# A change to a kernel

A Trainium2 kernel in raw Bass. Each change is traced through the code before it is run; then its result is given, and at the end why.

## The inputs

The reference program's inputs, by name, type and shape:

~~~text
x: float32 [16, 256, 256]
ctx_768: float32 [16, 120, 192]
mask_BxS_bf1: bool [16, 256]
mask_BxS2_bf1: bool [16, 120]
L0_xattn_Wq: float32 [256, 512]
L0_xattn_Wk: float32 [192, 512]
L0_xattn_Wv: float32 [192, 512]
L0_xattn_Wo: float32 [512, 256]
L0_xattn_bo: float32 [256]
L0_ffn_weight: float32 [256, 256]
L0_ffn_bias: float32 [256]
L1_xattn_w_q: float32 [256, 256]
L1_xattn_b_q: float32 [256]
L1_xattn_w_k: float32 [192, 256]
L1_xattn_b_k: float32 [256]
L1_xattn_w_v: float32 [192, 256]
L1_xattn_b_v: float32 [256]
L1_xattn_w_o: float32 [256, 256]
L1_xattn_b_o: float32 [256]
L1_ffn_gate_w: float32 [16, 256]
L1_ffn_expert_w: float32 [16, 256, 256]
L1_ffn_expert_b: float32 [16, 256]
L2_xattn_Wq: float32 [256, 1024]
L2_xattn_Wk: float32 [192, 1024]
L2_xattn_Wv: float32 [192, 1024]
L2_xattn_Wout: float32 [1024, 256]
L2_xattn_bout: float32 [256]
L2_ffn_ternary_weight: int32 [256, 256]
L2_ffn_bias: float32 [256]
L2_ffn_act_scale: float32 []
L3_xattn_Wq: float32 [256, 128]
L3_xattn_Wk: float32 [192, 128]
L3_xattn_Wv: float32 [192, 256]
L3_xattn_W_film_in: float32 [256, 512]
L3_xattn_b_film_in: float32 [512]
L3_xattn_W_film_out: float32 [256, 512]
L3_xattn_b_film_out: float32 [512]
L3_xattn_g_norm_in: float32 [256]
L3_xattn_b_norm_in: float32 [256]
L3_xattn_g_norm_out: float32 [256]
L3_xattn_b_norm_out: float32 [256]
L3_xattn_g_ffn: float32 [256]
L3_xattn_b_ffn: float32 [256]
L3_xattn_W1: float32 [256, 1024]
L3_xattn_b1: float32 [1024]
L3_xattn_W2: float32 [1024, 256]
L3_xattn_b2: float32 [256]
L3_xattn_log_dt: float32 [256]
L3_xattn_A_re: float32 [256, 64]
L3_xattn_A_im: float32 [256, 64]
L3_xattn_C_re: float32 [256, 64]
L3_xattn_C_im: float32 [256, 64]
L3_xattn_D_skip: float32 [256]
L3_xattn_mod_gate: float32 []
L3_ffn_Wr: float32 [8, 256]
L3_ffn_Wqkv: float32 [8, 256, 384]
L3_ffn_Wo: float32 [8, 128, 256]
~~~

## The kernel

This version passes the check below. Parts that the changes do not touch are left out, as marked.

~~~python
from contextlib import ExitStack
import numpy as np
import concourse.bass as bass
from concourse import mybir
F32 = mybir.dt.float32
BF16 = mybir.dt.bfloat16
F32R = mybir.dt.float32r
I32 = mybir.dt.int32
U32 = mybir.dt.uint32
U8 = mybir.dt.uint8
ALU = mybir.AluOpType
ACT = mybir.ActivationFunctionType
AX = mybir.AxisListType
P = 128
B, S, D = 16, 256, 256
NCTX, DC = 120, 192
LANES = S // P
TILES = B * LANES
DK = D // P
CP = DC // 2
# ... lines 21 to 24 left out
        self.sem, self.base = sem, 0
    def count(self, n):
        return self.base + n + 1
class Chain:
    def __init__(self, eng, sem):
        self.eng, self.sem, self.n = eng, sem, 0
    def restart(self):
        if self.n:
            self.eng.sem_clear(self.sem)
        self.n = 0
    def restart_always(self):
        self.eng.sem_clear(self.sem)
        self.n = 0
    def link(self, instruction):
        self.n += 1
        instruction.then_inc(self.sem, 1)
        self.eng.wait_ge(self.sem, self.n)
# ... lines 42 to 49 left out
class Whole:
    def __init__(self, nc, io, ctx):
        self.nc, self.io = nc, io
        self.x_res = ctx.enter_context(nc.sbuf_tensor("x_res", [P, TILES + 1, D], F32))
        self.ident = ctx.enter_context(nc.sbuf_tensor("ident", [P, P], F32))
        self.ident16 = ctx.enter_context(nc.sbuf_tensor("ident16", [P, P], BF16))
        self.ones = ctx.enter_context(nc.sbuf_tensor("ones", [P, P], F32))
# ... lines 57 to 59 left out
        self.mean_var = ctx.enter_context(nc.sbuf_tensor("mean_var", [P, LANES, 2], F32))
        self.rstd = ctx.enter_context(nc.sbuf_tensor("rstd", [P, LANES], F32))
        self.psum = ctx.enter_context(nc.psum_tensor("psum", [P, 8, 512], F32))
# ... lines 63 to 69 left out
    def lane(self, s):
        return self.psum[:, 4 * s:4 * s + 4, :]
    def advance(self, **events):
        for name, n in events.items():
            self.counters[name].base += n
LOOKED_BACK = ("x_updated", "kv_ready", "exped", "attn_ready", "gated_used", "prob_t_psum", "prob_t_ready",
               "prob_t_ready2", "film_out_ready", "xn_kept", "xn_t_psum", "gather_psum", "gather_kept", "rope_kept")
def load_x(nc, w):
    loaded = w.counter("inputs_loaded")
    for name in LOOKED_BACK:
        w.counter(name).base = 1
    with nc.Block() as block:
        @block.sync
        def _(sp):
# ... lines 84 to 90 left out
            sp.dma_start(w.ident[:, :], w.io["ident"]).then_inc(loaded.sem, 16)
            sp.wait_ge(loaded.sem, 16 * 5)
        @block.vector
        def _(dve):
            dve.memset(w.ones[:, :], 1.0)
            dve.memset(w.x_res[:, TILES, :], 0.0)
# ... lines 97 to 99 left out
            dve.tensor_copy(w.ident16[:, :], w.ident[:, :])
    loaded.base += 16 * 5
def store_x(nc, w, out):
    stored = w.counter("output_stored")
    with nc.Block() as block:
        @block.sync
        def _(sp):
            out_tiles = out.rearrange("b (l p) d -> p (b l) d", p=P)
            step = TILES // 4
            for c in range(4):
                sp.dma_start(out_tiles[:, c * step:(c + 1) * step, :],
                             w.x_res[:, c * step:(c + 1) * step, :]).then_inc(stored.sem, 16)
            sp.wait_ge(stored.sem, 16 * 4)
def layernorm_stats(dve, w, chain, u, s):
    chain.link(dve.bn_stats(w.stats[:, s, :], w.x_res[:, u, :]))
    dve.bn_aggr(w.mean_var[:, s, :], w.stats[:, s, :]).then_inc(w.counter("stats_ready").sem, 1)
def layernorm_rstd(pool, w, chain, u, s):
    pool.wait_ge(w.counter("stats_ready").sem, w.counter("stats_ready").count(u))
    chain.link(pool.tensor_tensor(w.rstd[:, s:s + 1], w.mean_var[:, s, 1:2], w.eps[:, 0:1], ALU.add))
    pool.tensor_tensor(w.rstd[:, s:s + 1], w.rstd[:, s:s + 1], w.neg_half[:, 0:1],
                       ALU.pow).then_inc(w.counter("rstd_ready").sem, 1)
def layernorm_apply(dve, w, xn, u, s):
    dve.wait_ge(w.counter("rstd_ready").sem, w.counter("rstd_ready").count(u))
    return dve.tensor_scalar(xn, w.x_res[:, u, :], w.mean_var[:, s, 0:1], w.rstd[:, s:s + 1],
                             ALU.subtract, ALU.mult)
def transpose_tile(pe, w, xn, bank, ident):
    for k in range(DK):
        last = pe.transpose(bank[:, k * P:(k + 1) * P], xn[:, k * P:(k + 1) * P], ident)
    return last
def attention_stage(tag, heads, dim, q_w, k_w, v_w, o_w, o_b, q_b=None, k_b=None, v_b=None):
    pad = max(dim, 32)
    inner = heads * pad
    parts = inner // P
    per = P // pad
    scale = float(dim) ** -0.5
    def stage(nc, w, ctx):
        io = w.io
        def sb(name, shape, dt=F32):
            return ctx.enter_context(nc.sbuf_tensor(f"{tag}_{name}", shape, dt))
        wq = sb("wq", [P, DK, inner])
# ... lines 140 to 161 stand in the diff
        loaded = w.counter("weights_loaded")
        loads = []
        if padded:
            for k in range(DK):
                loads.append((wq[:, k, :].rearrange("p (h e) -> p h e", e=pad)[:, :, 0:dim],
                              io[q_w][k * P:(k + 1) * P, :].rearrange("p (h e) -> p h e", e=dim)))
            for k in range(2):
                for dst, src in ((wk, io[k_w]), (wv, io[v_w])):
                    loads.append((dst[:, k, :].rearrange("p (h e) -> p h e", e=pad)[:, :, 0:dim],
                                  src[k * CP:(k + 1) * CP, :].rearrange("p (h e) -> p h e", e=dim)))
            for r in range(per):
                loads.append((wo[r * pad:r * pad + dim, :, :],
                              io[o_w].rearrange("(k r e) n -> r e k n", r=per, e=dim)[r]))
        else:
            loads.append((wq[:, :, :], io[q_w].rearrange("(k p) n -> p k n", p=P)))
            loads.append((wk[:, :, :], io[k_w].rearrange("(k p) n -> p k n", p=CP)))
            loads.append((wv[:, :, :], io[v_w].rearrange("(k p) n -> p k n", p=CP)))
            loads.append((wo[:, :, :], io[o_w].rearrange("(k p) n -> p k n", p=P)))
        if biased:
            for r in range(per):
# ... lines 182 to 203 stand in the diff
                if padded:
                    sp.wait_ge(cleared.sem, cleared.count(0))
                for dst, src in loads:
                    sp.dma_start(dst, src).then_inc(loaded.sem, 16)
                sp.wait_ge(loaded.sem, all_loaded)
            @block.gpsimd
            def _(pool):
                chain = Chain(pool, w.chains["pool"])
                if padded:
                    for t in (wq, wk, wv, wo):
                        pool.memset(t[:, :, :], 0.0)
                    for t in (bq, bk):
# ... lines 216 to 378 stand in the diff
    def stage(nc, w, ctx):
        io = w.io
        def sb(name, shape, dt=F32):
            return ctx.enter_context(nc.sbuf_tensor(f"{tag}_{name}", shape, dt))
        w_t = sb("w_t", [P, DK, D], BF16)
        w_scale = sb("w_scale", [P, D])
        bias = sb("bias", [P, D])
        prepare(nc, w, sb, w_t, w_scale, bias)
        xn = sb("xn", [P, LANES, D])
        x_scale = sb("x_scale", [P, LANES])
        x_inv = sb("x_inv", [P, LANES])
        x_q = sb("x_q", [P, LANES, D], BF16)
        x_qt = sb("x_qt", [P, LANES, DK, P], BF16)
        x_bias = sb("x_bias", [P, LANES, D])
        scaled = sb("scaled", [P, LANES, D])
        sig = w.counter
        xn_ready, xn_t_psum, xn_t_ready = sig("xn_ready"), sig("xn_t_psum"), sig("xn_t_ready")
        out_psum, x_updated, x_biased = sig("out_psum"), sig("x_updated"), sig("x_biased")
        with nc.Block() as block:
            @block.gpsimd
            def _(pool):
                chain = Chain(pool, w.chains["pool"])
                with pool.Fori(0, B) as i:
                    for s in range(LANES):
                        layernorm_rstd(pool, w, chain, i * LANES + s, s)
                    chain.restart()
                    for s in range(LANES):
                        u = i * LANES + s
                        pool.wait_ge(x_updated.sem, x_updated.count(i * LANES - 1))
                        pool.tensor_tensor(x_bias[:, s, :], w.x_res[:, u, :], bias[:, :],
                                           ALU.add).then_inc(x_biased.sem, 1)
            @block.vector
            def _(dve):
                chain = Chain(dve, w.chains["dve"])
                with dve.Fori(0, B) as i:
                    for s in range(LANES):
                        layernorm_stats(dve, w, chain, i * LANES + s, s)
                    for s in range(LANES):
                        u = i * LANES + s
                        chain.link(layernorm_apply(dve, w, xn[:, s, :], u, s))
                        if per_token:
                            chain.link(dve.tensor_reduce(x_scale[:, s:s + 1], xn[:, s, :], AX.X, ALU.max,
# ... lines 421 to 423 left out
                            chain.link(dve.reciprocal(x_inv[:, s:s + 1], x_scale[:, s:s + 1]))
# ... lines 425 to 432 left out
                        dve.tensor_scalar(x_q[:, s, :], xn[:, s, :], 127.0, None,
                                          ALU.min).then_inc(xn_ready.sem, 1)
                    for s in range(LANES):
                        u = i * LANES + s
                        dve.wait_ge(out_psum.sem, out_psum.count(u))
# ... lines 438 to 447 left out
                        dve.engine_nop().then_inc(x_updated.sem, 1)
                    chain.restart()
            @block.scalar
            def _(act):
                with act.Fori(0, B) as i:
                    for s in range(LANES):
                        u = i * LANES + s
                        act.wait_ge(xn_t_psum.sem, xn_t_psum.count(u))
                        act.activation(x_qt[:, s, :, :],
                                       w.lane(s)[:, 0, 0:P].bitcast(BF16).rearrange("p (k t) -> p k t", t=P),
                                       ACT.Copy).then_inc(xn_t_ready.sem, 1)
            @block.tensor
            def _(pe):
                with pe.Fori(0, B) as i:
                    for s in range(LANES):
                        pe.wait_ge(xn_ready.sem, xn_ready.count(i * LANES + s))
                        transpose_tile(pe, w, x_q[:, s, :], w.lane(s)[:, 0, 0:P].bitcast(BF16),
                                       w.ident16[:, :]).then_inc(xn_t_psum.sem, 1)
                    for s in range(LANES):
                        u = i * LANES + s
                        pe.wait_ge(xn_t_ready.sem, xn_t_ready.count(u))
# ... lines 469 to 471 left out
                        last.then_inc(out_psum.sem, 1)
# ... lines 473 to 476 left out
def prepare_int8(nc, w, sb, w_t, w_scale, bias):
# ... lines 478 to 484 left out
    with nc.Block() as block:
        @block.sync
        def _(sp):
            sp.dma_start(weight[:, :, :], w.io["L0_ffn_weight"].rearrange("(m p) n -> p m n", p=P)
                         ).then_inc(loaded.sem, 16)
            sp.dma_start(bias[:, :], w.io["L0_ffn_bias"].partition_broadcast(P)).then_inc(loaded.sem, 16)
            sp.wait_ge(loaded.sem, all_loaded)
        @block.vector
        def _(dve):
# ... lines 494 to 506 left out
            dve.engine_nop().then_inc(quantised.sem, 1)
# ... lines 508 to 524 left out
    loaded.base = all_loaded
    w.advance(w_quantised=1, w_turned=1)
def prepare_ternary(nc, w, sb, w_t, w_scale, bias):
# ... lines 528 to 530 left out
    with nc.Block() as block:
        @block.sync
        def _(sp):
            sp.dma_start(weight[:, :, :], w.io["ternary_t"].rearrange("(k p) n -> p k n", p=P)
                         ).then_inc(loaded.sem, 16)
            sp.dma_start(bias[:, :], w.io["L2_ffn_bias"].partition_broadcast(P)).then_inc(loaded.sem, 16)
            sp.dma_start(w_scale[:, 0:1], w.io["act_scale"].partition_broadcast(P)).then_inc(loaded.sem, 16)
# ... lines 538 to 546 left out
    loaded.base = all_loaded
EXPERTS = 16
PAIRS = EXPERTS // 2
def experts_stage(nc, w, ctx):
    io = w.io
    def sb(name, shape, dt=F32):
        return ctx.enter_context(nc.sbuf_tensor(f"moe_{name}", shape, dt))
# ... lines 554 to 560 left out
    ones_r = sb("ones_r", [2, P], F32R)
    is_low = sb("is_low", [2, 1])
    iota = sb("iota", [P, EXPERTS])
    xn = sb("xn", [P, LANES, D])
    xn_t = sb("xn_t", [P, LANES, DK, P])
    xn_high = sb("xn_high", [P, LANES, DK, P], F32R)
    xn_low = sb("xn_low", [P, LANES, DK, P], F32R)
    top = sb("top", [P, LANES])
    e = sb("e", [P, LANES, EXPERTS])
    total = sb("total", [P, LANES])
# ... lines 571 to 579 left out
    sig = w.counter
# ... lines 581 to 585 left out
    xn_ready, xn_t_psum, xn_t_ready = sig("xn_ready"), sig("xn_t_psum"), sig("xn_t_ready")
    parts_ready = sig("xn_parts_ready")
    gate_psum, shifted, exped = sig("scores_psum"), sig("shifted"), sig("exped")
# ... lines 589 to 591 left out
    with nc.Block() as block:
        @block.sync
        def _(sp):
            sp.dma_start(gate[:, :, :], io["gate_t"].rearrange("(k p) e -> p k e", p=P)).then_inc(loaded.sem, 16)
            sp.dma_start(iota[:, :], io["iota"][0:EXPERTS].partition_broadcast(P)).then_inc(loaded.sem, 16)
# ... lines 597 to 605 left out
        def _(pool):
            chain = Chain(pool, w.chains["pool"])
            def prepare(u, s):
                layernorm_rstd(pool, w, chain, u, s)
                pool.wait_ge(xn_t_ready.sem, xn_t_ready.count(u))
                pool.tensor_tensor(xn_low[:, s, :, :], xn_t[:, s, :, :], xn_high[:, s, :, :].bitcast(F32),
                                   ALU.subtract).then_inc(parts_ready.sem, 1)
# ... lines 613 to 619 left out
        def _(dve):
            chain = Chain(dve, w.chains["dve"])
            dve.wait_ge(loaded.sem, few_loaded)
            def shift(u, s):
# ... lines 624 to 626 left out
                dve.tensor_scalar(e[:, s, :], logits, top[:, s:s + 1], None, ALU.subtract
                                  ).then_inc(shifted.sem, 1)
            def pick_two(u, s):
                dve.wait_ge(exped.sem, exped.count(u))
# ... lines 631 to 656 left out
            layernorm_apply(dve, w, xn[:, 0, :], 0, 0).then_inc(xn_ready.sem, 1)
# ... lines 658 to 665 left out
            with dve.Fori(0, B) as i:
                chain.restart_always()
                for s in range(LANES):
                    u = i * LANES + s
                    for p in range(PAIRS):
# ... lines 671 to 673 left out
                        if p == NORM_AT:
                            layernorm_apply(dve, w, xn[:, 1 - s, :], u + 1, 1 - s).then_inc(xn_ready.sem, 1)
# ... lines 676 to 719 left out
        def _(pe):
            def normalised(u, s):
# ... lines 722 to 755 left out
    loaded.base = few_loaded
# ... lines 757 to 759 left out
    w.advance(expert_psum=TILES * PAIRS, gated_ready=TILES * PAIRS, gated_used=TILES * PAIRS,
              we_high_ready=CUTS, we_low_ready=CUTS, expert_bias_ready=1)
def global_attention_stage(nc, w, ctx):
    heads, dim = 8, 128
    inner = heads * dim
# ... lines 765 to 767 left out
    TURN = 4
    NORM_AT, TURN_AT, QUERY_AT = 2, 3, 5
    io = w.io
    def sb(name, shape, dt=F32):
        return ctx.enter_context(nc.sbuf_tensor(f"global_{name}", shape, dt))
    KEYS = B * NCTX
    KT = KEYS // P
    k_t = sb("k_t", [P, heads, KEYS])
    v = sb("v", [P, KT, inner])
    sig = w.counter
    loaded, projected, copied = sig("weights_loaded"), sig("kv_ready"), sig("kv_copied")
    with ExitStack() as once, nc.Block() as block:
        wk = once.enter_context(nc.sbuf_tensor("global_wk", [CP, 2, inner], F32))
        wv = once.enter_context(nc.sbuf_tensor("global_wv", [CP, 2, inner], F32))
        ctx_t = once.enter_context(nc.sbuf_tensor("global_ctx_t", [CP, 2, KEYS], F32))
# ... lines 783 to 821 left out
    loaded.base = all_loaded
    w.advance(kv_ready=len(groups), kv_copied=(len(groups) + 1) // 2, kv_copied2=len(groups) // 2)
    wq = sb("wq", [P, DK, inner])
    wo = sb("wo", [P, heads, D])
    xn = sb("xn", [P, D])
    xn_t = sb("xn_t", [P, DK, P])
    q_t = sb("q_t", [P, heads, P])
    top = sb("top", [P, chunks])
    bias = sb("bias", [P, 2])
    part_sum = sb("part_sum", [P, heads, chunks])
    inverse = sb("inverse", [P, 2])
    prob = sb("prob", [P, 2, KEYS])
    prob_t = sb("prob_t", [P, 2, TURN, P])
    attn_t = sb("attn_t", [P, 2, P])
    all_loaded = loaded.base + 32
    turns = [list(range(t * TURN, min((t + 1) * TURN, KT))) for t in range(chunks)]
    xn_ready, xn_t_psum, xn_t_ready = sig("xn_ready"), sig("xn_t_psum"), sig("xn_t_ready")
    q_psum, q_ready = sig("q_psum"), sig("q_ready")
    scores_psum, bias_ready, exped = sig("scores_psum"), sig("shifted"), sig("exped")
    prob_t_psum, even_ready, odd_ready = sig("prob_t_psum"), sig("prob_t_ready"), sig("prob_t_ready2")
    attn_psum, attn_ready = sig("attn_psum"), sig("attn_ready")
    out_psum, x_updated = sig("out_psum"), sig("x_updated")
    with nc.Block() as block:
# ... lines 845 to 857 left out
        def _(dve):
            chain = Chain(dve, w.chains["dve"])
            dve.wait_ge(loaded.sem, all_loaded)
            def maximum(n, h):
                for c in range(chunks):
                    dve.wait_ge(scores_psum.sem, scores_psum.count(n * chunks + c))
                    ins = dve.tensor_reduce(top[:, c:c + 1], w.psum[:, c, 0:chunk], AX.X, ALU.max)
# ... lines 865 to 868 left out
            def turn(n, t):
                dve.wait_ge(prob_t_psum.sem, prob_t_psum.count(n * chunks + t))
                size = len(turns[t])
                dve.tensor_copy(prob_t[:, t % 2, 0:size, :],
                                w.psum[:, 4 + t % 2, 0:size * P].rearrange("p (k t) -> p k t", t=P)
                                ).then_inc((odd_ready if t % 2 else even_ready).sem, 1)
# ... lines 875 to 915 left out
        def _(act):
            act.wait_ge(loaded.sem, all_loaded)
            def exponential(n, h):
                act.wait_ge(bias_ready.sem, bias_ready.count(n))
                for c in range(chunks):
                    act.activation(prob[:, h % 2, c * chunk:(c + 1) * chunk], w.psum[:, c, 0:chunk], ACT.Exp,
                                   bias=bias[:, h % 2:h % 2 + 1], scale=scale,
                                   accum_out=part_sum[:, h % heads, c:c + 1]).then_inc(exped.sem, 1)
            def normalised(u):
# ... lines 925 to 941 left out
        def _(pe):
            pe.wait_ge(loaded.sem, all_loaded)
            def scores(n, h, first=False):
# ... lines 945 to 949 left out
            def turn(n, h, t):
                if t == 0:
                    pe.wait_ge(exped.sem, exped.count(n * chunks + chunks - 1))
                ready = odd_ready if t % 2 else even_ready
                pe.wait_ge(ready.sem, ready.count(n * 2 + t // 2 - 1))
                for j, kt in enumerate(turns[t]):
                    last = pe.transpose(w.psum[:, 4 + t % 2, j * P:(j + 1) * P],
                                        prob[:, h % 2, kt * P:(kt + 1) * P], w.ident[:, :])
                last.then_inc(prob_t_psum.sem, 1)
# ... lines 959 to 974 left out
            def normalised(u):
# ... lines 976 to 1019 left out
    loaded.base = all_loaded
    n_heads = TILES * heads
    w.advance(**{name: TILES + 1 for name in ("stats_ready", "rstd_ready", "xn_ready", "xn_t_psum", "xn_t_ready")})
    w.advance(q_psum=2 * TILES + 2, q_ready=2 * TILES + 2, shifted=n_heads + 1)
    w.advance(scores_psum=(n_heads + 1) * chunks, exped=(n_heads + 1) * chunks)
    w.advance(**{name: n_heads for name in ("attn_psum", "attn_ready", "out_psum", "x_updated")})
    w.advance(prob_t_psum=n_heads * chunks, prob_t_ready=n_heads * 2, prob_t_ready2=n_heads * 2)
# ... lines 1027 to 1039 left out
FREQ = 2 * S
GROUP = P // SEQ_A
TWO_PI = 6.283185
def spectral_kernel(nc, w, ctx):
    io = w.io
    def keep(name, shape):
        return ctx.enter_context(nc.sbuf_tensor(f"ssm_{name}", shape, F32))
    by_cos, by_sin, by_last = (keep(n, [P, DK, D]) for n in ("by_cos", "by_sin", "by_last"))
    sig = w.counter
# ... lines 1049 to 1052 left out
    with ExitStack() as once, nc.Block() as block:
        def sb(name, shape):
            return once.enter_context(nc.sbuf_tensor(f"ssm_{name}", shape, F32))
# ... lines 1056 to 1059 left out
        r, turn, tan, cos, sin, half = (sb(n, [P, D]) for n in ("r", "turn", "tan", "cos", "sin", "half"))
# ... lines 1061 to 1082 left out
        def _(act):
# ... lines 1084 to 1091 left out
            for n, t in enumerate((sin, cos, half)):
                ins = act.activation(t[:, :], angle[:, n, :], ACT.Sin, scale=TWO_PI)
# ... lines 1094 to 1188 left out
    loaded.base = all_loaded
    gathered.base += 16 * GROUP
    w.advance(ssm_dve=4, ssm_act=7, states_made=1, lag_psum=1, lag_copied=1, spectra_psum=1)
    return by_cos, by_sin, by_last
def selective_stage(nc, w, ctx):
    heads, dim, top_k = 4, 32, 32
# ... lines 1195 to 1197 left out
    io = w.io
    by_cos, by_sin, by_last = spectral_kernel(nc, w, ctx)
    def sb(name, shape, dt=F32):
        return ctx.enter_context(nc.sbuf_tensor(f"sel_{name}", shape, dt))
    wq = sb("wq", [P, DK, heads * dim])
    wk = sb("wk", [CP, 2, heads * dim])
    wv = sb("wv", [CP, 2, D])
# ... lines 1205 to 1208 left out
    is_low = sb("is_low", [2, 1])
    ones_r = sb("ones_r", [2, P], F32R)
    rows = {n: sb(n, [P, D]) for n in ("g_norm_in", "b_norm_in", "g_ffn", "b_ffn", "g_norm_out", "b_norm_out",
# ... lines 1212 to 1222 left out
    ctx_t = sb("ctx_t", [CP, 2, B, NCTX])
    ctx_b = sb("ctx_b", [CP, 2, NCTX])
    k_t = sb("k_t", [P, NCTX])
    v = sb("v", [NCTX, D])
    xl_t = sb("xl_t", [P, DK, LANES, P])
    q_t = sb("q_t", [P, LANES, P])
    score = sb("score", [P, heads, LANES, NCTX])
    rest = sb("rest", [P, heads, LANES, NCTX])
    top = sb("top", [P, heads, LANES])
    best = sb("best", [P, heads, LANES, 8])
    total = sb("total", [P, heads, LANES])
# ... lines 1234 to 1250 left out
    sig = w.counter
    loaded = sig("weights_loaded")
    film_b_ready, spec_ready = sig("film_b_ready"), sig("spec_ready")
    loads = [(wq[:, :, :], io["L3_xattn_Wq"].rearrange("(k p) n -> p k n", p=P)),
# ... lines 1255 to 1307 left out
    with nc.allow_non_contiguous_dma(reason="biases by partition"), nc.Block() as block:
# ... lines 1309 to 1320 left out
                    pool.tensor_copy(ctx_b[:, :, :], ctx_t[:, :, i, :]).then_inc(c_["ctx_copied"].sem, 1)
# ... lines 1322 to 1345 left out
        def _(dve):
# ... lines 1347 to 1359 left out
            def stats(half, i, which, x):
                st, mean_var, _ = norms[half]
                for s in range(LANES):
                    ins = dve.bn_stats(st[:, s, :], x(s))
# ... lines 1364 to 1386 left out
                    dve.tensor_copy(v[:, :], w.psum[0:NCTX, 0, P:P + D]).then_inc(c_["kv_copied"].sem, 1)
# ... lines 1388 to 1390 left out
                        "p (l t) -> p l t", t=P)).then_inc(c_["q_ready"].sem, 1)
# ... lines 1392 to 1414 left out
                    dve.engine_nop().then_inc(c_["shifted"].sem, 1)
# ... lines 1416 to 1475 left out
                    dve.tensor_tensor(tiles, tiles, y[:, :, :], ALU.add).then_inc(c_["x_updated"].sem, 1)
# ... lines 1477 to 1491 left out
                                   scale=scale).then_inc(c_["exped"].sem, 1)
# ... lines 1493 to 1534 left out
                    last.then_inc(c_["kv_ready"].sem, 1)
# ... lines 1536 to 1547 left out
                    last.then_inc(c_["q_psum"].sem, 1)
# ... lines 1549 to 1556 left out
                    last.then_inc(c_["scores_psum"].sem, 1)
# ... lines 1558 to 1621 left out
    loaded.base = all_loaded
    w.advance(**{name: B for name in once})
    w.advance(film_b_ready=1, spec_ready=2 * B, film_out_ready=B, hid_psum=4 * B, hid_ready=4 * B, stats_a=2 * B, rstd_a=2 * B, stats_b=2 * B,
              rstd_b=2 * B)
def chosen_attention_stage(nc, w, ctx):
# ... lines 1627 to 1629 left out
    GROUPS = 2
    io = w.io
    N = B * slots
    def sb(name, shape, dt=F32):
        return ctx.enter_context(nc.sbuf_tensor(f"cho_{name}", shape, dt))
# ... lines 1635 to 1639 left out
    wo = sb("wo", [P, experts, D])
# ... lines 1641 to 1650 left out
    xn = sb("xn", [P, LANES, D])
    xn_t = sb("xn_t", [P, LANES, DK, P])
# ... lines 1653 to 1656 left out
    sig = w.counter
    loaded = sig("weights_loaded")
    loads = [(wr[:, :, :], io["wr_t"].rearrange("(k p) e -> p k e", p=P))]
# ... lines 1660 to 1666 left out
    xn_ready, xn_t_psum, xn_t_ready = sig("xn_ready"), sig("xn_t_psum"), sig("xn_t_ready")
    gate_psum, exped = sig("scores_psum"), sig("exped")
# ... lines 1669 to 1758 left out
    loaded.base = all_loaded
    w.advance(choice_step=3, choice_turned=3)
# ... lines 1761 to 1805 left out
    w.advance(xn_kept=B, hot_ready=TILES, gather_psum=B, gather_kept=2 * B, rope_kept=2 * B)
# ... lines 1807 to 1852 left out
    w.advance(qkv_psum=experts, half_swapped=2 * experts, qkv_kept=experts, v_kept=experts)
    q_b = sb("q_b", [P, experts, slots])
    v_b = sb("v_b", [P, experts, slots])
    masked = sb("masked", [P, GROUPS, P])
    top = sb("top", [P, GROUPS])
    total = sb("total", [P, GROUPS])
    prob_t = sb("prob_t", [P, GROUPS, P])
# ... lines 1860 to 1863 left out
    staged, scores_psum, shifted = sig("staged"), sig("scores_psum"), sig("shifted")
    prob_t_psum, prob_t_ready = sig("prob_t_psum"), sig("prob_t_ready")
    attn_psum, attn_ready, put_psum, put_ready = (sig(n) for n in ("attn_psum", "attn_ready", "put_psum",
                                                                  "put_ready"))
    hot_t_psum, hot_t_ready, out_psum, x_updated = (sig(n) for n in ("hot_t_psum", "hot_t_ready", "out_psum",
                                                                    "x_updated"))
    inverse_ready = sig("inverse_ready")
# ... lines 1871 to 1973 left out
    w.advance(staged=B)
# ... lines 1975 to 1990 left out
    turn = 2.0 * np.pi / FREQ
# ... lines 1992 to 1995 left out
    last = np.cos(np.pi * t)
# ... lines 1997 to 2049 left out
    arrays, io = {}, {}
    for name, a in lay_out(inputs).items():
        arrays[f"in_{name}"] = a
        io[name] = nc.dram_tensor(f"in_{name}", a.shape, mybir.dt.from_np(a.dtype), kind="ExternalInput").ap()
# ... lines 2054 to 2057 left out
~~~

## The check

Each version is built for the chip and then run in the instruction-level simulator with its race detector on. The run must end, and the outputs must be finite and agree with the reference within bounds. A version can fail by a data race, a semaphore race, a deadlock, NaN or inf, wrong values, a read of memory that it has not written, or a refusal by the build. The simulator fills memory that was never written with NaN and refuses most reads of bytes that still belong to an earlier tile.

## Change 1, to the kernel above

~~~diff
--- before.py
+++ after.py
@@ -140,22 +140,28 @@
         wk = sb("wk", [CP, 2, inner])
         wv = sb("wv", [CP, 2, inner])
         wo = sb("wo", [P, parts, D])
-        bo = sb("bo", [1, D])
+        bo = sb("bo", [2, D])
+        bo_high = sb("bo_high", [2, D], F32R)
+        bo_parts = sb("bo_parts", [2, D], F32R)
+        bv_high = sb("bv_high", [2, inner], F32R)
+        bv_parts = sb("bv_parts", [2, inner], F32R)
+        is_low = sb("is_low", [2, 1])
+        ones_r = sb("ones_r", [2, P], F32R)
         ctx_t = sb("ctx_t", [CP, 2, B, NCTX])
         ctx_b = sb("ctx_b", [CP, 2, NCTX])
         bq = sb("bq", [P, parts])
         bk = sb("bk", [P, parts])
-        bv = sb("bv", [1, inner])
+        bv = sb("bv", [2, inner])
         k_t = sb("k_t", [P, parts, NCTX])
         v = sb("v", [NCTX, inner])
         xn = sb("xn", [P, LANES, D])
-        xn_t = sb("xn_t", [P, LANES, DK, P])
-        q_t = sb("q_t", [P, LANES, parts, P])
-        top = sb("top", [P, LANES, per, parts])
-        total = sb("total", [P, LANES, per, parts])
+        xn_t = sb("xn_t", [P, DK, P])
+        q_t = sb("q_t", [P, parts, P])
+        top = sb("top", [P, per, parts])
+        total = sb("total", [P, per, parts])
         prob = sb("prob", [P, LANES, per, parts, NCTX])
-        prob_t = sb("prob_t", [NCTX, LANES, per, parts, P])
-        attn_t = sb("attn_t", [P, LANES, parts, P])
+        prob_t = sb("prob_t", [NCTX, per, parts, P])
+        attn_t = sb("attn_t", [P, parts, P])
         padded = pad != dim
         biased = q_b is not None
         cleared = w.counter("weights_cleared")
@@ -182,22 +188,33 @@
                 for dst, src in ((bq, io[q_b]), (bk, io[k_b])):
                     loads.append((dst[r * pad:r * pad + dim, :],
                                   src.rearrange("(k r e) -> r e k", r=per, e=dim)[r]))
-            loads.append((bv[:, :].rearrange("p (h e) -> p h e", e=pad)[:, :, 0:dim],
-                          io[v_b].rearrange("(a h e) -> a h e", a=1, e=dim)))
-        loads.append((bo[:, :], io[o_b].rearrange("(a n) -> a n", a=1)))
+            for row in range(2):
+                loads.append((bv[row:row + 1, :].rearrange("p (h e) -> p h e", e=pad)[:, :, 0:dim],
+                              io[v_b].rearrange("(a h e) -> a h e", a=1, e=dim)))
+        loads.append((bo[:, :], io[o_b].partition_broadcast(2)))
         loads.append((ctx_t[:, :, :, :], io["ctx_t"].rearrange("(k p) b j -> p k b j", p=CP)))
         all_loaded = loaded.base + 16 * len(loads)
         sig = w.counter
-        ctx_copied, kv_ready, kv_copied = sig("ctx_copied"), sig("kv_ready"), sig("kv_copied")
+        ctx_copied, k_psum, k_ready, v_psum, v_ready = (
+            sig(n) for n in ("ctx_copied", "k_psum", "k_ready", "v_psum", "v_ready"))
         xn_ready, xn_t_psum, xn_t_ready = sig("xn_ready"), sig("xn_t_psum"), sig("xn_t_ready")
         q_psum, q_ready = sig("q_psum"), sig("q_ready")
         scores_psum, shifted, exped = sig("scores_psum"), sig("shifted"), sig("exped")
-        inverse_ready, normalised = sig("inverse_ready"), sig("normalised")
+        normalised, rows_split = sig("normalised"), sig("rows_split")
         prob_t_psum, prob_t_ready = sig("prob_t_psum"), sig("prob_t_ready")
         attn_psum, attn_ready = sig("attn_psum"), sig("attn_ready")
         out_psum, x_updated = sig("out_psum"), sig("x_updated")
-        def blocks_of(bank_view):
-            return bank_view[:, 0:per, 0:parts * NCTX].rearrange("p r (k j) -> p r k j", j=NCTX)
+        scores = w.psum[:, 0:per, 0:parts * NCTX].rearrange("p r (k j) -> p r k j", j=NCTX)
+        def turns(eng, turn):
+            def some(t):
+                return lambda ahead: 0 <= t + ahead < TILES
+            for t in range(-3, 0):
+                turn(t, t % LANES, t // LANES, some(t))
+            with eng.Fori(0, B - 2) as i:
+                for s in range(LANES):
+                    turn(i * LANES + s, s, i, lambda ahead: True)
+            for t in range(TILES - 4, TILES):
+                turn(t, t % LANES, t // LANES, some(t))
         with nc.allow_non_contiguous_dma(reason="padded weights"), nc.Block() as block:
             @block.sync
             def _(sp):
@@ -216,163 +233,176 @@
                         pool.memset(t[:, :], 0.0)
                     pool.memset(bv[:, :], 0.0).then_inc(cleared.sem, 1)
                 pool.wait_ge(loaded.sem, all_loaded)
-                with pool.Fori(0, B) as i:
-                    pool.wait_ge(kv_ready.sem, kv_ready.count(i - 1))
-                    pool.tensor_copy(ctx_b[:, :, :], ctx_t[:, :, i, :]).then_inc(ctx_copied.sem, 1)
-                    for s in range(LANES):
-                        layernorm_rstd(pool, w, chain, i * LANES + s, s)
-                    chain.restart()
-                    for s in range(LANES):
-                        u = i * LANES + s
-                        pool.wait_ge(inverse_ready.sem, inverse_ready.count(u))
-                        pool.tensor_tensor(
-                            prob[:, s, :, :, :], prob[:, s, :, :, :],
-                            total[:, s, :, :].unsqueeze(3).to_broadcast([P, per, parts, NCTX]),
-                            ALU.mult).then_inc(normalised.sem, 1)
+                def turn(t, s, batch, exists):
+                    if s == 0:
+                        chain.restart_always()
+                    if exists(3):
+                        layernorm_rstd(pool, w, chain, t + 3, 1 - s)
+                    if s == 0 and exists(2):
+                        if exists(0):
+                            pool.wait_ge(v_psum.sem, v_psum.count(batch))
+                        pool.tensor_copy(ctx_b[:, :, :], ctx_t[:, :, batch + 1, :]).then_inc(ctx_copied.sem, 1)
+                turns(pool, turn)
+                chain.restart_always()
             @block.vector
             def _(dve):
                 chain = Chain(dve, w.chains["dve"])
                 dve.wait_ge(loaded.sem, all_loaded)
-                with dve.Fori(0, B) as i:
-                    for s in range(LANES):
-                        layernorm_stats(dve, w, chain, i * LANES + s, s)
-                    for s in range(LANES):
-                        u = i * LANES + s
-                        layernorm_apply(dve, w, xn[:, s, :], u, s).then_inc(xn_ready.sem, 1)
-                    dve.wait_ge(kv_ready.sem, kv_ready.count(i))
-                    dve.tensor_copy(v[:, :], w.lane(1)[0:NCTX, 3, 0:inner]).then_inc(kv_copied.sem, 1)
-                    for s in range(LANES):
-                        u = i * LANES + s
-                        dve.wait_ge(q_psum.sem, q_psum.count(u))
-                        src = w.lane(s)[:, 1, 0:parts * P].rearrange("p (k t) -> p k t", t=P)
+                dve.tensor_scalar(is_low[:, :], w.ident[0:2, 1:2], -1.0, None, ALU.mult)
+                chain.link(dve.tensor_copy(ones_r[:, :], w.ones[0:2, :]))
+                for raw, high, both in ((bo, bo_high, bo_parts),) + (((bv, bv_high, bv_parts),) if biased else ()):
+                    chain.link(dve.tensor_copy(high[:, :], raw[:, :]))
+                    chain.link(dve.scalar_tensor_tensor(both[:, :], high[:, :].bitcast(F32), is_low[:, :],
+                                                        raw[:, :], ALU.mult, ALU.add))
+                dve.engine_nop().then_inc(rows_split.sem, 1)
+                def turn(t, s, batch, exists):
+                    if s == 0:
+                        chain.restart_always()
+                    p = 1 - s
+                    all_keys = [P, per, parts, NCTX]
+                    if exists(1):
+                        dve.wait_ge(scores_psum.sem, scores_psum.count(t + 1))
+                        chain.link(dve.tensor_reduce(top[:, :, :], scores, AX.X, ALU.max))
+                        dve.tensor_tensor(prob[:, p, :, :, :], scores,
+                                          top[:, :, :].unsqueeze(3).to_broadcast(all_keys),
+                                          ALU.subtract).then_inc(shifted.sem, 1)
+                    if exists(3):
+                        layernorm_stats(dve, w, chain, t + 3, p)
+                    if exists(1):
+                        dve.wait_ge(exped.sem, exped.count(t + 1))
+                        chain.link(dve.tensor_reduce(total[:, :, :], prob[:, p, :, :, :], AX.X, ALU.add))
+                        chain.link(dve.reciprocal(total[:, :, :], total[:, :, :]))
+                        dve.tensor_tensor(prob[:, p, :, :, :], prob[:, p, :, :, :],
+                                          total[:, :, :].unsqueeze(3).to_broadcast(all_keys),
+                                          ALU.mult).then_inc(normalised.sem, 1)
+                    if exists(3):
+                        layernorm_apply(dve, w, xn[:, p, :], t + 3, p).then_inc(xn_ready.sem, 1)
+                    if exists(2):
+                        dve.wait_ge(q_psum.sem, q_psum.count(t + 2))
+                        src = w.psum[:, 1, 0:parts * P].rearrange("p (k t) -> p k t", t=P)
                         if biased:
-                            dve.tensor_tensor(q_t[:, s, :, :], src,
-                                              bq[:, :].unsqueeze(2).to_broadcast([P, parts, P]),
-                                              ALU.add).then_inc(q_ready.sem, 1)
+                            ins = dve.tensor_tensor(q_t[:, :, :], src,
+                                                    bq[:, :].unsqueeze(2).to_broadcast([P, parts, P]), ALU.add)
                         else:
-                            dve.tensor_copy(q_t[:, s, :, :], src).then_inc(q_ready.sem, 1)
-                    for s in range(LANES):
-                        u = i * LANES + s
-                        dve.wait_ge(scores_psum.sem, scores_psum.count(u))
-                        scores = blocks_of(w.lane(s))
-                        chain.link(dve.tensor_reduce(top[:, s, :, :], scores, AX.X, ALU.max))
-                        dve.tensor_tensor(
-                            prob[:, s, :, :, :], scores,
-                            top[:, s, :, :].unsqueeze(3).to_broadcast([P, per, parts, NCTX]),
-                            ALU.subtract).then_inc(shifted.sem, 1)
-                    for s in range(LANES):
-                        u = i * LANES + s
-                        dve.wait_ge(exped.sem, exped.count(u))
-                        chain.link(dve.tensor_reduce(total[:, s, :, :], prob[:, s, :, :, :], AX.X, ALU.add))
-                        dve.reciprocal(total[:, s, :, :], total[:, s, :, :]).then_inc(inverse_ready.sem, 1)
-                    for s in range(LANES):
-                        u = i * LANES + s
-                        dve.wait_ge(prob_t_psum.sem, prob_t_psum.count(u))
-                        dve.tensor_copy(prob_t[:, s, :, :, :],
-                                        w.lane(s)[0:NCTX, 0:per, 0:parts * P]
-                                        .rearrange("p r (k t) -> p r k t", t=P)).then_inc(prob_t_ready.sem, 1)
-                    for s in range(LANES):
-                        u = i * LANES + s
-                        dve.wait_ge(out_psum.sem, out_psum.count(u))
-                        dve.tensor_tensor(w.x_res[:, u, :], w.lane(s)[:, 1, 0:D], w.x_res[:, u, :],
+                            ins = dve.tensor_copy(q_t[:, :, :], src)
+                        ins.then_inc(q_ready.sem, 1)
+                    if exists(0):
+                        dve.wait_ge(out_psum.sem, out_psum.count(t))
+                        dve.tensor_tensor(w.x_res[:, t, :], w.psum[:, 0, 0:D], w.x_res[:, t, :],
                                           ALU.add).then_inc(x_updated.sem, 1)
-                    chain.restart()
+                turns(dve, turn)
+                chain.restart_always()
             @block.scalar
             def _(act):
                 act.wait_ge(loaded.sem, all_loaded)
-                with act.Fori(0, B) as i:
-                    act.wait_ge(kv_ready.sem, kv_ready.count(i))
-                    k_psum = w.lane(0)[:, 3, 0:parts * NCTX].rearrange("p (k j) -> p k j", j=NCTX)
-                    for k in range(parts):
-                        last = act.activation(k_t[:, k, :], k_psum[:, k, :], ACT.Identity,
-                                              bias=bk[:, k:k + 1] if biased else 0.0)
-                    last.then_inc(kv_copied.sem, 1)
-                    for s in range(LANES):
-                        u = i * LANES + s
-                        act.wait_ge(xn_t_psum.sem, xn_t_psum.count(u))
-                        act.activation(xn_t[:, s, :, :],
-                                       w.lane(s)[:, 0, 0:D].rearrange("p (k t) -> p k t", t=P),
+                def turn(t, s, batch, exists):
+                    if exists(0):
+                        act.wait_ge(prob_t_psum.sem, prob_t_psum.count(t))
+                        act.activation(prob_t[:, :, :, :], w.psum[0:NCTX, 4:4 + per, 0:parts * P]
+                                       .rearrange("p r (k t) -> p r k t", t=P),
+                                       ACT.Copy).then_inc(prob_t_ready.sem, 1)
+                        act.wait_ge(attn_psum.sem, attn_psum.count(t))
+                        act.activation(attn_t[:, :, :],
+                                       w.psum[:, 4, 0:parts * P].rearrange("p (k t) -> p k t", t=P),
+                                       ACT.Copy).then_inc(attn_ready.sem, 1)
+                    if exists(2):
+                        act.wait_ge(xn_t_psum.sem, xn_t_psum.count(t + 2))
+                        act.activation(xn_t[:, :, :], w.psum[:, 0, 0:D].rearrange("p (k t) -> p k t", t=P),
                                        ACT.Copy).then_inc(xn_t_ready.sem, 1)
-                    for s in range(LANES):
-                        u = i * LANES + s
-                        act.wait_ge(shifted.sem, shifted.count(u))
-                        act.activation(prob[:, s, :, :, :], prob[:, s, :, :, :], ACT.Exp,
+                    if exists(1):
+                        act.wait_ge(shifted.sem, shifted.count(t + 1))
+                        act.activation(prob[:, 1 - s, :, :, :], prob[:, 1 - s, :, :, :], ACT.Exp,
                                        scale=scale).then_inc(exped.sem, 1)
-                    for s in range(LANES):
-                        u = i * LANES + s
-                        act.wait_ge(attn_psum.sem, attn_psum.count(u))
-                        act.activation(attn_t[:, s, :, :],
-                                       w.lane(s)[:, 0, 0:parts * P].rearrange("p (k t) -> p k t", t=P),
-                                       ACT.Copy).then_inc(attn_ready.sem, 1)
+                    if s == 0 and exists(2):
+                        act.wait_ge(k_psum.sem, k_psum.count(batch + 1))
+                        for k in range(parts):
+                            last = act.activation(k_t[:, k, :], w.psum[:, 3, k * NCTX:(k + 1) * NCTX],
+                                                  ACT.Identity, bias=bk[:, k:k + 1] if biased else 0.0)
+                        last.then_inc(k_ready.sem, 1)
+                    if s == 1 and exists(1):
+                        act.wait_ge(v_psum.sem, v_psum.count(batch + 1))
+                        act.activation(v[:, :], w.psum[0:NCTX, 2, 0:inner], ACT.Copy).then_inc(v_ready.sem, 1)
+                turns(act, turn)
             @block.tensor
             def _(pe):
                 pe.wait_ge(loaded.sem, all_loaded)
-                with pe.Fori(0, B) as i:
-                    pe.wait_ge(ctx_copied.sem, ctx_copied.count(i))
-                    pe.wait_ge(x_updated.sem, x_updated.count(i * LANES - 1))
-                    for m in range(parts):
-                        for k in range(2):
-                            pe.matmul(w.lane(0)[:, 3, m * NCTX:(m + 1) * NCTX], wk[:, k, m * P:(m + 1) * P],
-                                      ctx_b[:, k, :], start=(k == 0), stop=(k == 1))
-                    for k in range(2):
-                        last = pe.matmul(w.lane(1)[0:NCTX, 3, 0:inner], ctx_b[:, k, :], wv[:, k, :],
-                                         start=(k == 0), stop=(k == 1 and not biased))
-                    if biased:
-                        last = pe.matmul(w.lane(1)[0:NCTX, 3, 0:inner], w.ones[0:1, 0:NCTX], bv[:, :],
-                                         start=False, stop=True)
-                    last.then_inc(kv_ready.sem, 1)
-                    for s in range(LANES):
-                        pe.wait_ge(xn_ready.sem, xn_ready.count(i * LANES + s))
-                        transpose_tile(pe, w, xn[:, s, :], w.lane(s)[:, 0, :],
-                                       w.ident[:, :]).then_inc(xn_t_psum.sem, 1)
-                    for s in range(LANES):
-                        pe.wait_ge(xn_t_ready.sem, xn_t_ready.count(i * LANES + s))
-                        for m in range(parts):
-                            for k in range(DK):
-                                last = pe.matmul(w.lane(s)[:, 1, m * P:(m + 1) * P],
-                                                 wq[:, k, m * P:(m + 1) * P], xn_t[:, s, k, :],
-                                                 start=(k == 0), stop=(k == DK - 1))
-                        last.then_inc(q_psum.sem, 1)
-                    pe.wait_ge(kv_copied.sem, kv_copied.base + 2 * i + 2)
-                    for s in range(LANES):
-                        pe.wait_ge(q_ready.sem, q_ready.count(i * LANES + s))
+                pe.wait_ge(rows_split.sem, rows_split.count(0))
+                def turn(t, s, batch, exists):
+                    if exists(0):
+                        pe.wait_ge(normalised.sem, normalised.count(t))
+                        for r in range(per):
+                            for k in range(parts):
+                                last = pe.transpose(w.psum[0:NCTX, 4 + r, k * P:(k + 1) * P],
+                                                    prob[:, s, r, k, :], w.ident[:, :])
+                        last.then_inc(prob_t_psum.sem, 1)
+                    if exists(1):
+                        if s == 1:
+                            pe.wait_ge(k_ready.sem, k_ready.count(batch + 1))
+                        else:
+                            pe.wait_ge(v_ready.sem, v_ready.count(batch))
+                        if exists(-1):
+                            pe.wait_ge(x_updated.sem, x_updated.count(t - 1))
+                        pe.wait_ge(q_ready.sem, q_ready.count(t + 1))
                         for r in range(per):
                             for k in range(parts):
                                 rows = slice(r * pad, (r + 1) * pad)
-                                last = pe.matmul(w.lane(s)[:, r, k * NCTX:(k + 1) * NCTX],
-                                                 q_t[rows, s, k, :], k_t[rows, k, :], start=True, stop=True)
+                                last = pe.matmul(w.psum[:, r, k * NCTX:(k + 1) * NCTX],
+                                                 q_t[rows, k, :], k_t[rows, k, :], start=True, stop=True)
                         last.then_inc(scores_psum.sem, 1)
-                    for s in range(LANES):
-                        pe.wait_ge(normalised.sem, normalised.count(i * LANES + s))
-                        for r in range(per):
-                            for k in range(parts):
-                                last = pe.transpose(w.lane(s)[0:NCTX, r, k * P:(k + 1) * P],
-                                                    prob[:, s, r, k, :], w.ident[:, :])
-                        last.then_inc(prob_t_psum.sem, 1)
-                    for s in range(LANES):
-                        pe.wait_ge(prob_t_ready.sem, prob_t_ready.count(i * LANES + s))
+                    if exists(0):
+                        pe.wait_ge(prob_t_ready.sem, prob_t_ready.count(t))
                         for k in range(parts):
                             for r in range(per):
                                 h = k * per + r
-                                last = pe.matmul(w.lane(s)[r * pad:(r + 1) * pad, 0, k * P:(k + 1) * P],
-                                                 v[:, h * pad:(h + 1) * pad], prob_t[:, s, r, k, :],
+                                last = pe.matmul(w.psum[r * pad:(r + 1) * pad, 4, k * P:(k + 1) * P],
+                                                 v[:, h * pad:(h + 1) * pad], prob_t[:, r, k, :],
                                                  start=True, stop=True)
                         last.then_inc(attn_psum.sem, 1)
-                    for s in range(LANES):
-                        pe.wait_ge(attn_ready.sem, attn_ready.count(i * LANES + s))
+                    if exists(1):
+                        pe.wait_ge(shifted.sem, shifted.count(t + 1))
+                    if exists(2):
+                        pe.wait_ge(xn_ready.sem, xn_ready.count(t + 2))
+                        transpose_tile(pe, w, xn[:, s, :], w.psum[:, 0, :], w.ident[:, :]).then_inc(xn_t_psum.sem, 1)
+                    if s == 0 and exists(2):
+                        pe.wait_ge(ctx_copied.sem, ctx_copied.count(batch + 1))
+                        for m in range(parts):
+                            for k in range(2):
+                                last = pe.matmul(w.psum[:, 3, m * NCTX:(m + 1) * NCTX],
+                                                 wk[:, k, m * P:(m + 1) * P], ctx_b[:, k, :],
+                                                 start=(k == 0), stop=(k == 1))
+                        last.then_inc(k_psum.sem, 1)
+                    if s == 1 and exists(1):
+                        if biased:
+                            pe.matmul(w.psum[0:NCTX, 2, 0:inner], ones_r[:, 0:NCTX], bv_parts[:, :], start=True,
+                                      stop=False)
+                        for k in range(2):
+                            last = pe.matmul(w.psum[0:NCTX, 2, 0:inner], ctx_b[:, k, :], wv[:, k, :],
+                                             start=(k == 0 and not biased), stop=(k == 1))
+                        last.then_inc(v_psum.sem, 1)
+                    if exists(2):
+                        pe.wait_ge(xn_t_ready.sem, xn_t_ready.count(t + 2))
+                        for m in range(parts):
+                            for k in range(DK):
+                                last = pe.matmul(w.psum[:, 1, m * P:(m + 1) * P],
+                                                 wq[:, k, m * P:(m + 1) * P], xn_t[:, k, :],
+                                                 start=(k == 0), stop=(k == DK - 1))
+                        last.then_inc(q_psum.sem, 1)
+                    if exists(0):
+                        pe.wait_ge(attn_ready.sem, attn_ready.count(t))
+                        pe.matmul(w.psum[:, 0, 0:D], ones_r[:, :], bo_parts[:, :], start=True, stop=False)
                         for k in range(parts):
-                            pe.matmul(w.lane(s)[:, 1, 0:D], attn_t[:, s, k, :], wo[:, k, :],
-                                      start=(k == 0), stop=False)
-                        pe.matmul(w.lane(s)[:, 1, 0:D], w.ones[0:1, :], bo[:, :], start=False,
-                                  stop=True).then_inc(out_psum.sem, 1)
+                            last = pe.matmul(w.psum[:, 0, 0:D], attn_t[:, k, :], wo[:, k, :],
+                                             start=False, stop=(k == parts - 1))
+                        last.then_inc(out_psum.sem, 1)
+                turns(pe, turn)
         loaded.base = all_loaded
         if padded:
             cleared.base += 1
-        w.advance(ctx_copied=B, kv_ready=B, kv_copied=2 * B)
-        w.advance(**{name: TILES for name in (
+        w.advance(**{name: B for name in ("ctx_copied", "k_psum", "k_ready", "v_psum", "v_ready")})
+        w.advance(rows_split=1, **{name: TILES for name in (
             "stats_ready", "rstd_ready", "xn_ready", "xn_t_psum", "xn_t_ready", "q_psum", "q_ready",
-            "scores_psum", "shifted", "exped", "inverse_ready", "normalised", "prob_t_psum",
-            "prob_t_ready", "attn_psum", "attn_ready", "out_psum", "x_updated")})
+            "scores_psum", "shifted", "exped", "normalised", "prob_t_psum", "prob_t_ready",
+            "attn_psum", "attn_ready", "out_psum", "x_updated")})
     return stage
 def quantised_stage(tag, prepare):
     per_token = tag == "int8"
~~~

### Trace

1. The diff in order.
   - Allocations: `bo`, `bv` become two rows. New: `bo_high`, `bo_parts`, `bv_high`, `bv_parts`, `is_low`, `ones_r`. `xn_t`, `q_t`, `top`, `total`, `prob_t`, `attn_t` lose their lane dimension.
   - Loads: both bias rows are loaded. Counters: `k_psum`, `k_ready`, `v_psum`, `v_ready`, `rows_split` come in; `kv_ready`, `kv_copied`, `inverse_ready` go. `turns` is new.
   - Pool: `rstd` for t+3, `ctx_b` for the next batch; normalising moves to Vector.
   - Vector: bias split, softmax of t+1, statistics of t+3, `q_t` of t+2, residual of t.
   - Scalar: `prob_t`, `attn_t` (t), `xn_t` (t+2), exp (t+1), `k_t`, `v`.
   - Tensor: fixed banks. 0 holds xn_t and out, 1 q, 2 v, 3 k, 0..per-1 scores, 4..4+per-1 prob_t, 4 attn.
   - Advances follow the new counters.

2. The trips. With B=16 and TILES=32, `turns` runs t=-3,-2,-1, then the loop t=0..27, then `range(TILES - 4, TILES)` = 28..31. t=-3 gives s=1; t=-2 gives s=0, batch -1; t=-1 gives s=1, batch -1. Inside the loop t+3 is at most 30, so the constant True is right for `exists(0)` to `exists(3)`. Tiles 0..31 each get every step once. `ctx_copied`, K and V run for batch+1 = 0..15, matching the advance of B.

3. Bias rows. `is_low` from `w.ident[0:2, 1:2]` times -1 is [0, -1]. `both` = high·is_low + raw gives raw rounded in row 0 and raw - high in row 1, whose sum under `ones_r` is the bias. Is `is_low` finished before its read? Two linked instructions lie between, and the Trainium skill calls the Vector queue strict FIFO; `chain.link` waits on a later instruction there. `engine_nop` increments `rows_split` after the last link, and Tensor waits for it before `ones_r` or `bo_parts` is read. In the padded case `bv` is memset whole before the loads, via `cleared`.

4. Could the start-up deadlock? At t=-3 Vector issues stats(0), Pool rstd(0), Vector apply(0). At t=-2 Tensor transposes xn(0), Scalar copies, Tensor makes K(0) once Pool's `ctx_copied` reaches one, then q(0); Vector copies `q_t`. At t=-1 Tensor waits `k_ready.count(0)` and `q_ready.count(0)`, both already on their way. In a middle turn, t=10, Tensor needs normalised(10) from Vector's turn 9; Vector needs scores(11), which Tensor issues without any Vector step of turn 10. Scalar reaches exp(11) after xn_t(12), which Tensor issues after shifted(11). No cycle.

5. K, V and context reuse. `k_t` for batch+1 is written after `k_psum`, which follows scores(t+1) on Tensor; matmuls complete in program order per the Trainium skill. `v` is written after `v_psum`, behind attn(t). Lane 0 of the new batch meets `v_ready.count(batch)` before its attn. Pool rewrites `ctx_b` after `v_psum.count(batch)`: at t=0 that is the V of t=-1. These hold.

6. Single-copy SBUF buffers. `q_t` (t+2) follows q_psum(t+2), behind scores(t+1). `xn_t` (t+2) follows a transpose issued behind q(t+1). `prob_t` (t) follows prob_t_psum(t), behind attn(t-1). `attn_t` (t) follows attn_psum(t), behind out(t-1). `prob[:, p]` for t+1 is written after scores_psum(t+1), behind the transposes of t-1. `xn[:, p]` likewise. All are closed by Tensor order plus the increment.

7. Chain semaphores. `restart_always` runs at even t, after the last linked wait on the same engine; t=0 and t=28 both clear. Odd turns continue the Python count, so the loop's second lane agrees with its first. The final clear leaves zero for the next stage.

8. Banks 1 to 7. Banks 1, 2, 3 hold scores(t+1) when per is large; Tensor waits `shifted.count(t + 1)` before K, V and q overwrite them. Scores wait `q_ready`, `k_ready` or `v_ready` and so follow the readers of banks 1 to 3. Bank 4 is free by `attn_ready` of the turn before, and by `prob_t_ready` before attn.

9. Bank 0. Writers are xn_t(t+2), scores(t+1) and out(t); readers are Scalar for xn_t, and Vector for scores and for `w.psum[:, 0, 0:D]` in the residual. For a middle turn, t=10: `x_updated.count(9)` is waited before scores(11), `shifted` before xn_t(12), `xn_t_ready` before out(10). All ordered. The `x_updated` wait, however, sits inside `if exists(1):`.

10. The last turns. At t=30, `exists(1)` holds, so Tensor waits `x_updated.count(29)`; scores(31) go to bank 0, shifted(31) is waited, out(30) is written. At t=31, `exists(1)` and `exists(2)` are false. Tensor then waits only `normalised.count(31)`, `prob_t_ready.count(31)` and `attn_ready.count(31)`, and starts `pe.matmul(w.psum[:, 0, 0:D], ones_r[:, :], bo_parts[:, :], start=True, stop=False)`.

11. Does any of those waits imply that Vector has read out(30)? Vector's turn 30 increments normalised(31) first and only afterwards meets `out_psum.count(30)` and reads bank 0. So normalised(31) comes before that read. The two Scalar increments depend on `prob_t_psum` and `attn_psum`, both Tensor's; Scalar has no wait on `x_updated`. No path leads from Vector's read of tile 30 to Tensor's write of tile 31. Timing would usually let the read end during two matmul and copy hops, but no wait enforces it. The Trainium skill's PSUM page makes a matmul write beside a Vector access to the same bank and quadrant a collision, unarbitrated.

12. Weighing. Start-up, reuse, counts and chains close. The open place is bank 0 between the residual read of tile 30 and the output matmul of tile 31, unordered on every schedule though perhaps not overlapping in time. Wrong values would need the write to win by chance, so the forecast is the race detector reporting that pair in the first attention stage.

Verdict before the run: it fails with a data race (chance of passing: 21 in 100).

### Result

The version failed with a data race.

~~~text
PsumBankConflict: PSUM bank conflict (core 0): PE WRITE(psum) and the earlier DVE READ(psum) both use PSUM bank 0, partitions 0-31, and nothing orders them: the earlier instruction is DVE instruction #329 and engine PE is only synchronized with DVE instructions through #328.
Prior Instruction I-330 : DVE TensorTensor wait:S[out_psum]>=31 out=[dt.float32@x_res_set+7680:[[8448, 128], [1, 256]]] in=[dt.float32@psum_set:[[4096, 128], [1, 256]], dt.float32@x_res_set+7680:[[8448, 128], [1, 256]]] op=AluOpType.add  update:S[x_updated]++1
Current Instruction I-767 :  PE Matmult wait:S[attn_ready]>=33 out=[dt.float32@psum_set:[[4096, 128], [1, 256]]] in=[dt.float32r@self0_bo_parts_set:[[256, 2], [1, 256]], dt.float32r@self0_ones_r_set:[[128, 2], [1, 128]]] start_tensor_calc=True stop_tensor_calc=False tile_size=(32, 128) tile_position=(0, 0) 
~~~

## Trying a fix

Steps 10 and 11 found it. DVE I-330, `out_psum` >= 31, is the bank 0 read of tile 30; PE I-767, `attn_ready` >= 33 with base 1, is tile 31's first output matmul. The repair here is to make that matmul wait for `x_updated.count(30)`, only where `exists(1)` is false.

~~~diff
--- before.py
+++ after.py
@@ -390,4 +390,6 @@
                     if exists(0):
                         pe.wait_ge(attn_ready.sem, attn_ready.count(t))
+                        if not exists(1):
+                            pe.wait_ge(x_updated.sem, x_updated.count(t - 1))
                         pe.matmul(w.psum[:, 0, 0:D], ones_r[:, :], bo_parts[:, :], start=True, stop=False)
                         for k in range(parts):
~~~

The wait is emitted once per stage, at t=31, and orders Vector's read of tile 30 before the write. Vector reaches that read after `out_psum.count(30)`, issued in Tensor's turn 30, so no cycle arises. No count or buffer changes. Earlier turns keep their wait before the scores. The remaining risk is a fault in a later attention stage, with other values of `per`, or in a following stage, that this stop hid. Chance of passing: 88 in 100.

The patched version passed the check.

The run confirms that the ordering of tile 30's residual read before tile 31's output matmul was what the check missed, and that no later stage hid another fault; the patched version was not run on a chip. The patch cures the fault. It gives up only the overlap of that read and that write, once per attention stage. Any earlier place in Tensor's turn 31 would also serve, but one ahead of the attention matmuls would hold more work back. The words "only where `exists(1)` is false" ask more than a repair needs: in every other turn that writes an output tile, the added wait would repeat the one before the scores and do no harm.

## Why change 1 failed

The rule comes from the message and the Trainium skill's PSUM page: Tensor writing a bank and quadrant that Vector is accessing is a collision, not arbitrated. Before the change each lane had its own banks, and Tensor waited for `x_updated.count(i * LANES - 1)` at the top of every trip, under no guard.

On a chip the order is equally unenforced, with harm if the write overlaps the read or lands before it. The transposes, attention matmuls and two Scalar copies in between make either unlikely (not run).

The trace in hindsight. The forecast was right. Steps 10 and 11 decided it, and both hold. The recount agrees: `turns` covers t=-3 to 31, and K and V each run 16 times. The message settles the pair and the stage (`self0`). Step 11's remark that timing "would usually let the read end" is a guess that no run shows.

To carry over. When a software pipeline's stages are guarded by existence tests, run the last trip by hand: a wait that protects a later write must not sit under the guard of another stage that ends earlier, unless something else orders that write in the trips that the guard leaves out.
